# A change to a kernel

A Trainium2 kernel in raw Bass. Each change is traced through the code before it is run; then its result is given, and at the end why.

## The inputs

The reference program's inputs, by name, type and shape:

~~~text
x: float32 [32, 64, 1024]
itok_B_78_3631: int32 [32]
itok_B_0_23: int32 [32]
L0_cond_log_dt: float32 [64]
L0_cond_C: float32 [64, 64, 2]
L0_cond_log_A_real: float32 [64, 64]
L0_cond_A_imag: float32 [64, 64]
L0_cond_D: float32 [64]
L1_cond_W: float32 [1024, 1024]
L1_cond_b: float32 [1024]
L1_cond_lora_As: float32 [32, 1024, 16]
L1_cond_lora_Bs: float32 [32, 16, 1024]
~~~

## The kernel

This version passes the check below. Parts that the changes do not touch are left out, as marked.

~~~python
from contextlib import ExitStack
import concourse.bass as bass
from concourse import mybir
ALU = mybir.AluOpType
ACT = mybir.ActivationFunctionType
AX_X = mybir.AxisListType.X
F32 = mybir.dt.float32
F32R = mybir.dt.float32r
I32 = mybir.dt.int32
P = 128
B, H, L = 32, 64, 1024
N = 64
Q = 128
ND = L // Q
G = 8
NG = H // G
R = 16
SLOTS = 32
NT = B // 2
WARM = 16
PI = 3.141592653589793
TWO_PI = 6.2831850
ROUND = 12582912.0
# ... lines 24 to 26 left out
NJ = Q + 1
MA, MB = 8, 16
C_J, C_EYE, C_M2, C_OFF, C_OFFX, C_LPOS, C_EXP, C_BM, C_SEL, C_END = (
    0, 129, 257, 321, 322, 323, 331, 355, 483, 485)
def constants():
    import numpy as np
    c = np.zeros((P, C_END), np.float32)
    p = np.arange(P)
# ... lines 35 to 47 left out
def conv_then_lora(nc, xT, xB, par, dvec, lens, slots, wT, bias2, loraA, loraB, consts, out):
    kpad = nc.dram_tensor("kpad", [2, G, 2 * Q], F32, kind="Internal").ap()
    with ExitStack() as ctx:
        def sb(name, shape, dt=F32, stack=ctx):
            return stack.enter_context(nc.sbuf_tensor(name, shape, dt))
        def sem(name):
            return ctx.enter_context(nc.semaphore(name))
# ... lines 55 to 59 left out
        before = ExitStack()
# ... lines 61 to 63 left out
        cst = sb("cst", [P, C_END])
# ... lines 65 to 67 left out
        KB = 3 * 32 + 2
# ... lines 69 to 71 left out
        bias_in, bias_hi = scratch[ones_rows, ND - 1, :], scratch[ones_rows, ND - 2, :]
        one = ExitStack()
        modes = sb("modes", [P, H + G, MB + MA], stack=one)
        mag = sb("mag", [P, G, NJ], stack=one)
        turn = sb("turn", [P, G, NJ], stack=one)
        phase = sb("phase", [P, G, NJ], stack=one)
        pows = sb("pows", [P, G, NJ], stack=one)
        vin = sb("vin", [P, G, P], stack=one)
        rot = sb("rot", [P, G, 2, N], stack=one)
        exps, toep, st = [], [], []
        def group_buffers(u):
            exps.append(sb(f"exps{u}", [P, G, Q], stack=one))
            toep.append(sb(f"toep{u}", [P, G, Q], stack=one))
            st.append(sb(f"st{u}", [P, G, ND - 1, B], stack=one))
        group_buffers(0)
        sa = sb("sa", [P, G, B], stack=one)
        sx = sb("sx", [P, G, B], stack=one)
        freq = sb("freq", [P, H + G], stack=one)
        lam_own = sb("lam_own", [P, H], stack=one)
        lam_cross = sb("lam_cross", [P, H], stack=one)
        coef = sb("coef", [P, H + G, 2], stack=one)
        len_sb = sb("len_sb", [P, B], I32, stack=one)
        d_sb = sb("d_sb", [G, NG], stack=one)
        kcol = sb("kcol", [P, G], stack=one)
        krow = sb("krow", [G, Q], stack=one)
        group_buffers(1)
        prm = exps[1][:].rearrange("p g j -> p (g j)")[:, 0:5 * H].rearrange("p (k h) -> p k h", k=5)
        zero = toep[1][0:2 * G, 0, :]
        one.close()
        two = ExitStack()
        a_raw = [sb(f"a_raw{u}", [P, 2, P], stack=two) for u in range(2)]
        b_raw = [sb(f"b_raw{u}", [2 * R, L], stack=two) for u in range(2)]
        xt = [sb(f"xt{u}", [P, ND, 2, H], stack=two) for u in range(2)]
        a_f = [sb(f"a_f{u}", [P, ND, 2 * R], stack=two) for u in range(2)]
        h_sum = sb("h_sum", [2 * R, P], stack=two)
        h_f32 = sb("h_f32", [2 * R, P], stack=two)
        zt = sb("zt", [P, ND, 2, H], stack=two)
# ... lines 109 to 114 left out
        psU = ctx.enter_context(nc.psum_tensor("psU", [P, G, 256], F32))
        psY = ctx.enter_context(nc.psum_tensor("psY", [P, 2, 512], F32))
        psV = ctx.enter_context(nc.psum_tensor("psV", [P, 2, 512], F32))
# ... lines 118 to 122 left out
        zeros_stored = sem("zeros_stored")
        k_stored = sem("k_stored")
        toep_ready = [sem(f"toep_ready{u}") for u in range(2)]
        dve_step = sem("dve_step")
# ... lines 127 to 133 left out
        whole_ready = sem("whole_ready")
        frac_ready = sem("frac_ready")
        sin_ready = sem("sin_ready")
        modes_ready = sem("modes_ready")
        mag_ready = sem("mag_ready")
        coef_ready = sem("coef_ready")
        rot_ready = sem("rot_ready")
        exps_ready = sem("exps_ready")
        fwd_ready = sem("fwd_ready")
        v_made = sem("v_made")
        v_ready = sem("v_ready")
        u_ready = sem("u_ready")
        kcol_ready = sem("kcol_ready")
        k_turned = sem("k_turned")
        krow_ready = sem("krow_ready")
        scan_step = sem("scan_step")
        crossed = sem("crossed")
        u_copied = sem("u_copied")
        pool_step = sem("pool_step")
        two_c = sem("two_c")
        y_ready = sem("y_ready")
        y_taken = sem("y_taken")
        mask_ready = sem("mask_ready")
        w_eye = sem("w_eye")
        w_hi_ready = sem("w_hi_ready")
        w_lo_ready = sem("w_lo_ready")
# ... lines 160 to 181 left out
        STEPS = 5 * (ND - 2)
        HELPED = ND - 2
        CG = 4
        HS = CG + 4
        EARLY = H - G
        YQ = G // 2
        def scan_base(q):
            return 0 if isinstance(q, int) and q == 0 else q * STEPS - HELPED
        def scan_end(q):
            return scan_base(q) + STEPS - (HELPED if isinstance(q, int) and q in (0, NG - 1) else 0)
        def wait_layer1(eng):
            eng.wait_ge(y_taken, 2 + NG * YQ)
        def fraction(eng, q):
            eng.wait_ge(whole_ready, q + 1)
            eng.tensor_tensor(phase[:], turn[:], phase[:], ALU.subtract).then_inc(frac_ready, 1)
        def powers(eng, q, half):
            eng.wait_ge(sin_ready, q + 1)
            eng.wait_ge(mag_ready, q + 2)
            if not (isinstance(q, int) and q == 0):
                eng.wait_ge(v_made, q * 2 - 2 + half + 1)
                eng.wait_ge(fwd_ready, q * 2 - 2 + half + 1)
            rows = slice(4 * half, 4 * half + 4)
            eng.tensor_tensor(pows[:, rows, :], phase[:, rows, :], mag[:, rows, :],
                              ALU.mult).then_inc(exps_ready, 1)
        def rotation(eng, q):
            if not (isinstance(q, int) and q == 0):
                eng.wait_ge(v_made, q * 2)
            else:
                eng.wait_ge(coef_ready, 4)
            eng.tensor_tensor(rot[:].rearrange("p c a n -> p (c a) n"),
                               cst[:, C_M2:C_M2 + N].unsqueeze(1).to_broadcast([P, 2 * G, N]),
                               coef[:, bass.ds(q * G, G), :].rearrange("p c a -> p (c a)").unsqueeze(2)
                               .to_broadcast([P, 2 * G, N]), ALU.mult).then_inc(rot_ready, 1)
        block = ctx.enter_context(nc.Block())
        @block.sync
        def _(sp):
            def load_x(g, u):
                sp.dma_start(x[:, bass.ds(g * G, G), :], xT[:, bass.ds(g * G, G), :]).then_inc(in_x[u], 16)
            def load_w(g):
                sp.dma_start(w_raw[:, bass.ds(g, 1), :], wT[:, bass.ds(g, 1), :]).then_inc(in_w, 16)
            def toeplitz(q, u):
                sp.wait_ge(krow_ready, q * 2 + 2)
                sp.dma_start(kpad[u, :, Q:2 * Q], krow[:]).then_inc(k_stored, 16)
                sp.wait_ge(k_stored, q * 16 + 16)
                if not isinstance(q, int) or q > 1:
                    sp.wait_ge(y_ready, q * YQ - YQ)
                src = bass.AP(tensor=kpad.tensor, offset=u * G * 2 * Q + 1, ap=[[1, P], [2 * Q, G], [1, Q]])
                sp.dma_start(toep[u][:], src).then_inc(toep_ready[u], 16)
            sp.dma_start(prm, par).then_inc(in_par, 16)
            sp.dma_start(len_sb[:], lens).then_inc(in_small, 16)
            sp.dma_start(d_sb[:], dvec).then_inc(in_small, 16)
            sp.dma_start(slot_ids[:], slots).then_inc(in_small, 16)
            load_x(0, 0)
            sp.wait_ge(zeros_made, 1)
            sp.dma_start(kpad[:, :, 0:Q].rearrange("u c q -> (u c) q"), zero).then_inc(zeros_stored, 16)
            load_x(1, 1)
            load_w(0)
            sp.wait_ge(zeros_stored, 16)
            toeplitz(0, 0)
            def group(g, u, i, more_x=True):
                if more_x:
                    sp.wait_ge(in_x[u], i * 16 + 16)
                    load_x(g + 2, u)
                sp.wait_ge(in_w, g * 16 + 16)
                load_w(g + 1)
                toeplitz(g + 1, 1 - u)
# ... lines 248 to 253 left out
            def load_xt(t, u):
                sp.dma_start(xt[u][:].rearrange("p d b h -> p (d b h)"), xB[bass.ds(t * P, P), :]).then_inc(in_xt[u], 16)
            def load_ab(t, u):
                for k in range(2):
                    s = sp.value_load(slot_ids[0:1, bass.ds(t * 2 + k, 1)], min_val=0, max_val=SLOTS - 1)
                    sp.dma_start(a_raw[u][:, k, :],
                                 loraA[bass.ds(s, 1)].rearrange("s p f -> (s p) f")).then_inc(in_a[u], 16)
                    sp.dma_start(b_raw[u][R * k:R * k + R, :],
                                 loraB[bass.ds(s, 1)].rearrange("s r f -> (s r) f")).then_inc(in_b[u], 16)
            sp.wait_ge(mag_ready, NG + 2)
            sp.wait_ge(sin_ready, NG + 1)
            for u in range(2):
                load_xt(u, u)
                load_ab(u, u)
            def tile(t, u, last=False):
                if not last:
                    sp.wait_ge(a_ready, t + 1)
                    sp.wait_ge(b_ready, t + 1)
                    load_ab(t + 2, u)
                    sp.wait_ge(h_ready, t + 1)
                    load_xt(t + 2, u)
                for half in range(2):
                    sp.wait_ge(out_taken, t * 2 + 4 + half + 1)
                    cols = slice(512 * half, 512 * half + 512)
                    sp.dma_start(out[bass.ds(t * P, P), cols], res[u][:, cols]).then_inc(out_stored[u], 16)
            with sp.Fori(0, NT // 2 - 1) as i:
                for u in range(2):
                    tile(i * 2 + u, u)
            for u in range(2):
                tile(NT - 2 + u, u, last=True)
            for u in range(2):
                sp.wait_ge(out_stored[u], 32 * (NT // 2 + 1))
        @block.tensor
        def _(pe):
            def make_v(q):
                pe.wait_ge(rot_ready, q + 1)
                for half in range(2):
                    pe.wait_ge(exps_ready, q * 2 + half + 1)
                    if not (isinstance(q, int) and q == 0):
                        pe.wait_ge(v_ready, q * 2 - 2 + half + 1)
                        if half == 0:
                            pe.wait_ge(krow_ready, q * 2)
                    for k in range(4):
                        c = 4 * half + k
                        mm = pe.matmul(psV[:, half, k * P:(k + 1) * P], pows[:, c, 0:Q],
                                       rot[:, c, :, :].rearrange("p a n -> p (a n)"), start=True, stop=True)
                    mm.then_inc(v_made, 1)
            def inject(q, u, i):
                pe.wait_ge(in_x[u], i * 16 + 16)
                for half in range(2):
                    pe.wait_ge(v_ready, q * 2 + half + 1)
                    if not (isinstance(q, int) and q == 0):
                        pe.wait_ge(u_copied, q * 2 - 2 + half + 1)
                    if isinstance(q, int) and q == 2 and half == 0:
                        pe.wait_ge(y_taken, 2 + YQ)
                    for k in range(4):
                        c = 4 * half + k
                        mm = pe.matmul(psU[:, c, 0:(ND - 1) * B], vin[:, c, :],
                                       x[:, bass.ds(q * G + c, 1), 0:(ND - 1) * B].rearrange("p a f -> p (a f)"),
                                       start=True, stop=True)
                    mm.then_inc(u_ready, 1)
            def turn_k(q):
                pe.wait_ge(kcol_ready, q + 1)
                pe.matmul(psV[0:G, 0, 0:Q], kcol[:], cst[:, C_EYE:C_EYE + Q],
                          start=True, stop=True).then_inc(k_turned, 1)
            def outputs_apart(g, u, i):
                pe.wait_ge(toep_ready[u], i * 16 + 16)
                pe.wait_ge(u_copied, 4 if g == 0 else 2 * NG)
                for c in range(G):
                    pe.matmul(psU[:, c, :], toep[u][:, c, :], x[:, g * G + c, :], start=(c % 2 == 0), stop=False)
                pe.wait_ge(fwd_ready, g * 2 + 2)
                pe.wait_ge(scan_step, scan_end(g))
                for c in range(G):
                    mm = pe.matmul(psU[:, c, B:256], exps[u][:, c, :],
                                   st[u][:, c, :, :].rearrange("p d b -> p (d b)"), start=False, stop=(c % 2 == 1))
                    if c % 2 == 1:
                        mm.then_inc(y_ready, 1)
            def outputs(g, u, i):
                for r in range(YQ):
                    pe.wait_ge(y_taken, g * YQ + r + 1)
                    for k in range(2):
                        c = 2 * r + k
                        if c == 0:
                            pe.wait_ge(toep_ready[u], i * 16 + 16)
                        pe.matmul(psY[:, r % 2, k * 256:(k + 1) * 256], toep[u][:, c, :],
                                  x[:, bass.ds(g * G + c, 1), :].rearrange("p a f -> p (a f)"),
                                  start=True, stop=False)
                        if c % 4 == 0:
                            pe.wait_ge(fwd_ready, g * 2 + c // 4 + 1)
                        if c == 0:
                            pe.wait_ge(scan_step, scan_end(g))
                        mm = pe.matmul(psY[:, r % 2, k * 256 + B:(k + 1) * 256], exps[u][:, c, :],
                                       st[u][:, c, :, :].rearrange("p d b -> p (d b)"), start=False, stop=True)
                    mm.then_inc(y_ready, 1)
            pe.wait_ge(in_small, 64)
            pe.wait_ge(lam_args, 1)
            for _ in range(WARM):
                pe.matmul(psV[:, 0, 0:256], cst[:, C_EYE:C_EYE + P], cst[:, 0:256], start=True, stop=True)
            make_v(0)
            inject(0, 0, 0)
            turn_k(0)
            make_v(1)
            inject(1, 1, 0)
            turn_k(1)
            def group(g, u, i):
                if isinstance(g, int) and g == 0:
                    outputs_apart(g, u, i)
                else:
                    outputs(g, u, i)
                make_v(g + 2)
                inject(g + 2, u, i + 1)
                turn_k(g + 2)
            for u in range(2):
                group(u, u, 0)
            with pe.Fori(1, 3) as i:
                for u in range(2):
                    group(i * 2 + u, u, i)
            outputs(6, 0, 3)
            outputs_apart(7, 1, 3)
            pe.wait_ge(bias_ready, 2)
            pe.wait_ge(ones_made, 2)
            def tile(t, u):
                acc = psU[:, 4 * u:4 * u + 4, :].rearrange("p a f -> p (a f)")
                pe.wait_ge(xs_lo_ready, t + 1)
                pe.wait_ge(a_ready, t + 1)
                for c in range(ND):
                    k = c % CG
                    mm = pe.matmul(psY[32 * k:32 * k + 2 * R, u, 0:P], a_f[u][:, c, :],
                                   xt[u][:, c, :, :].rearrange("p b h -> p (b h)"),
                                   start=(c < CG), stop=(c >= ND - CG))
                mm.then_inc(h_ready, 1)
                pe.wait_ge(w_lo_ready, NG)
                pe.wait_ge(out_taken, t * 2 + 2)
                for half in range(2):
# ... lines 388 to 395 left out
                    pe.matmul(acc[:, cols], h_stk[u][:, :], b_stk[u][:, cols],
                              start=False, stop=True).then_inc(out_ready, 1)
            with pe.Fori(0, NT // 2) as i:
                for u in range(2):
                    tile(i * 2 + u, u)
        @block.scalar
        def _(act):
            def turns(q, part=range(G)):
                if isinstance(q, int) and q == 0:
                    act.wait_ge(in_small, 64)
                    act.wait_ge(freq_ready, 2)
                else:
                    act.wait_ge(frac_ready, q)
                for c in part:
                    a = act.activation(turn[:, c, :], cst[:, C_J:C_J + NJ], ACT.Identity,
                                       bias=cst[:, C_OFF:C_OFF + 1], scale=freq[:, bass.ds(q * G + c, 1)])
                if c == G - 1:
                    a.then_inc(turn_ready, 1)
            def sines(q):
                act.wait_ge(frac_ready, q + 1)
                act.activation(phase[:], phase[:], ACT.Sin, scale=TWO_PI).then_inc(sin_ready, 1)
            def forward(q, u):
                for half in range(2):
                    act.wait_ge(exps_ready, q * 2 + half + 1)
                    if half == 0 and not isinstance(q, int):
                        act.wait_ge(y_ready, q * YQ - YQ)
                    rows = slice(4 * half, 4 * half + 4)
                    act.activation(exps[u][:, rows, :], pows[:, rows, 1:NJ],
                                   ACT.Copy).then_inc(fwd_ready, 1)
            def copy_v(q):
                for half in range(2):
                    act.wait_ge(v_made, q * 2 + half + 1)
                    if not (isinstance(q, int) and q == 0):
                        act.wait_ge(u_ready, q * 2 - 2 + half + 1)
                        act.wait_ge(kcol_ready, q)
                    act.activation(vin[:, 4 * half:4 * half + 4, :].rearrange("p c s -> p (c s)"),
                                   psV[:, half, :], ACT.Copy).then_inc(v_ready, 1)
            def copy_u(q, u, halves=(0, 1)):
                for half in halves:
                    act.wait_ge(u_ready, q * 2 + half + 1)
                    if half == 0 and not isinstance(q, int):
                        act.wait_ge(y_ready, q * YQ - YQ)
                    rows = slice(4 * half, 4 * half + 4)
                    act.activation(st[u][:, rows, :, :].rearrange("p c d b -> p c (d b)"),
                                   psU[:, rows, 0:(ND - 1) * B], ACT.Copy).then_inc(u_copied, 1)
            def k_rows(q):
                act.wait_ge(k_turned, q + 1)
                if not (isinstance(q, int) and q == 0):
                    act.wait_ge(k_stored, q * 16)
                act.activation(krow[:, 1:Q], psV[0:G, 0, 1:Q], ACT.Copy).then_inc(krow_ready, 1)
                act.activation(krow[:, 0:1], psV[0:G, 0, 0:1], ACT.Identity,
                               bias=d_sb[:, bass.ds(q, 1)]).then_inc(krow_ready, 1)
            def split_w(g):
                act.wait_ge(w_eye, g + 1)
                act.activation(w_hi[:, bass.ds(g, 1), :], w_raw[:, bass.ds(g, 1), :],
                               ACT.Copy).then_inc(w_hi_ready, 1)
            def take_y(g, r):
                act.wait_ge(y_ready, g * YQ + r + 1)
                y = psY[:, r % 2, :].rearrange("p (a f) -> p a f", a=2)
                if isinstance(g, int) and g in (0, NG - 1):
                    y = psU[:, 2 * r:2 * r + 2, :]
                act.activation(x[:, bass.ds(g * G + 2 * r, 2), :], y, ACT.Copy).then_inc(y_taken, 1)
            act.dma_start(cst[:], consts).then_inc(in_small, 16)
            act.dma_start(bias_in, bias2).then_inc(in_bias, 16)
            act.wait_ge(in_bias, 16)
            act.activation(b_stk[0][ones_rows, :], bias_in, ACT.Copy).then_inc(bias_step, 1)
            act.wait_ge(in_small, 64)
            act.wait_ge(bias_step, 1)
            act.activation(bias_hi, b_stk[0][ones_rows, :].bitcast(F32), ACT.Identity,
                           scale=cst[ones_rows, C_SEL:C_SEL + 1]).then_inc(bias_step, 1)
            act.activation(bias_in, bias_in, ACT.Identity,
                           scale=cst[ones_rows, C_SEL + 1:C_SEL + 2]).then_inc(bias_step, 1)
            tmp = st[1][:].rearrange("p g d b -> p (g d b)")
            act.wait_ge(rates_ready, 2)
            act.activation(tmp[:, 4 * H:5 * H], tmp[:, 2 * H:3 * H], ACT.Tanh, scale=0.5).then_inc(act_param, 1)
            act.activation(tmp[:, 5 * H:6 * H], tmp[:, 2 * H:3 * H], ACT.Exp, scale=float(Q)).then_inc(act_param, 1)
            turns(0, range(G // 2, G))
            act.wait_ge(lam_args, 1)
            act.activation(modes[:, 0:H, :], modes[:, 0:H, :], ACT.Exp).then_inc(modes_ready, 1)
            act.wait_ge(lam_args, 2)
            act.activation(tmp[:, 8 * H:12 * H], tmp[:, 8 * H:12 * H], ACT.Sin, scale=TWO_PI).then_inc(act_param, 1)
            sines(0)
            turns(1)
            forward(0, 0)
            copy_v(0)
            sines(1)
            copy_u(0, 0)
            k_rows(0)
            forward(1, 1)
            copy_v(1)
            sines(2)
            copy_u(1, 1)
            def group(g, u):
                k_rows(g + 1)
                split_w(g)
                parts = ((0, 8, 8, 8, 8) if isinstance(g, int) and g == 0 else (0, 1, 4, 7, 8))
                for r in range(YQ):
                    if parts[r + 1] > parts[r]:
                        turns(g + 3, range(parts[r], parts[r + 1]))
                    take_y(g, r)
                copy_v(g + 2)
                forward(g + 2, u)
                copy_u(g + 2, u, (0,))
                if isinstance(g, int) and g == 0:
                    copy_u(g + 2, u, (1,))
                    sines(g + 3)
                else:
                    sines(g + 3)
                    copy_u(g + 2, u, (1,))
            group(0, 0)
            act.wait_ge(bias_ready, 1)
            act.activation(b_stk[1][ones_rows, :], b_stk[0][ones_rows, :].bitcast(F32), ACT.Copy).then_inc(bias_ready, 1)
            group(1, 1)
            with act.Fori(1, 3) as i:
# ... lines 510 to 517 left out
            def split_x(t, u):
                act.wait_ge(out_ready, t * 2 + 2)
                act.wait_ge(x1_ready, t)
                act.activation(xs_hi[u][:].rearrange("p d f -> p (d f)"),
                               xt[u][:].rearrange("p d b h -> p (d b h)"), ACT.Copy).then_inc(xs_hi_ready, 1)
            def gather_a(t, u, i):
                act.wait_ge(in_a[u], i * 32 + 32)
                act.activation(a_f[u][:].rearrange("p c (k r) -> p c k r", k=2),
                               a_raw[u][:].rearrange("p k (c r) -> p c k r", r=R), ACT.Copy).then_inc(a_ready, 1)
            def take(t, u, i):
                for half in range(2):
                    act.wait_ge(out_ready, t * 2 + 4 + half + 1)
                    if half == 0:
                        act.wait_ge(out_stored[u], i * 32 + 32)
                    act.activation(res[u][:, 512 * half:512 * half + 512],
                                   psU[:, 4 * u + 2 * half:4 * u + 2 * half + 2, :].rearrange("p a f -> p (a f)"),
                                   ACT.Copy).then_inc(out_taken, 1)
            def split_first(rows, count):
                act.wait_ge(x1_first, count)
                act.activation(xs_hi[0][:].rearrange("p d (b h) -> p d b h", b=2)[:, :, :, rows],
                               xt[0][:, :, :, rows], ACT.Copy).then_inc(first_hi, 1)
            gather_a(0, 0, 0)
            take_y(7, 1)
# ... lines 541 to 555 left out
        def _(dve):
            count = [0]
            def step(ins):
                mark(ins)
                dve.wait_ge(dve_step, count[0])
            def mark(ins):
                count[0] += 1
                ins.then_inc(dve_step, 1)
            tmp = st[1][:].rearrange("p g d b -> p (g d b)")
            def col(k, n=1):
                return tmp[:, k * H:(k + n) * H]
            def whole(q):
                dve.wait_ge(turn_ready, q + 1)
                if not (isinstance(q, int) and q == 0):
                    dve.wait_ge(exps_ready, q * 2)
                dve.tensor_scalar(phase[:], turn[:], ROUND, -ROUND, ALU.add, ALU.add).then_inc(whole_ready, 1)
            def sum_k(q):
                dve.wait_ge(v_ready, q * 2 + 2)
                if not (isinstance(q, int) and q == 0):
                    dve.wait_ge(k_turned, q)
                dve.tensor_reduce(kcol[:], vin[:, :, 0:N], AX_X, ALU.add).then_inc(kcol_ready, 1)
            def scan(q, u, fillers, helped=False):
                base = scan_base(q)
                size = 4 if helped else 5
                fillers = list(fillers)
                def fill():
                    piece = fillers.pop(0) if fillers else None
                    if piece:
                        piece[0](*piece[1:])
                s = st[u]
                own = lam_own[:, bass.ds(q * G, G)].unsqueeze(2).to_broadcast([P, G, B])
                cross = lam_cross[:, bass.ds(q * G, G)].unsqueeze(2).to_broadcast([P, G, B])
                dve.wait_ge(u_copied, q * 2 + 2)
                if not (isinstance(q, int) and q == 0):
                    dve.wait_ge(scan_step, base)
                for d in range(1, ND - 1):
                    done = base + size * (d - 1)
                    if d > 1:
                        fill()
                        dve.wait_ge(scan_step, done)
                    dve.tensor_tensor(sa[:], s[:, :, d - 1, :], own, ALU.mult).then_inc(scan_step, 1)
                    dve.tensor_tensor(sx[0:N], s[N:P, :, d - 1, :], cross[N:P], ALU.mult).then_inc(scan_step, 1)
                    if not helped:
                        dve.tensor_tensor(sx[N:P], s[0:N, :, d - 1, :], cross[0:N], ALU.mult).then_inc(scan_step, 1)
                    dve.wait_ge(scan_step, done + 1)
                    dve.tensor_tensor(s[:, :, d, :], s[:, :, d, :], sa[:], ALU.add).then_inc(scan_step, 1)
                    fill()
                    dve.wait_ge(scan_step, done + size - 1)
                    if helped:
                        dve.wait_ge(crossed, (HELPED if q else 0) + d)
                    dve.tensor_tensor(s[:, :, d, :], s[:, :, d, :], sx[:], ALU.add).then_inc(scan_step, 1)
                while fillers:
                    fill()
# ... lines 609 to 633 left out
            dve.wait_ge(rates_ready, 2)
            dve.tensor_scalar(freq[:, 0:H], theta, 1.0 / (2 * PI), None, ALU.mult).then_inc(freq_ready, 1)
            dve.tensor_scalar(are, ea, -1.0, None, ALU.mult).then_inc(freq_ready, 1)
            dve.wait_ge(in_small, 64)
            jm = cst[:, C_EXP:C_EXP + MA + MB].unsqueeze(1).to_broadcast([P, H, MA + MB])
# ... lines 639 to 647 left out
            step(dve.tensor_tensor(args[:, 0:3 * H], args[:, 0:3 * H], wh, ALU.subtract))
            dve.tensor_scalar(args[:, 3 * H:4 * H], args[:, 2 * H:3 * H], 0.5, None, ALU.mult).then_inc(lam_args, 1)
            om, em1 = col(15), col(16)
            dve.wait_ge(act_param, 1)
# ... lines 652 to 665 left out
            mark(dve.tensor_tensor(sq, s_half, s_half, ALU.mult))
            step(dve.scalar_tensor_tensor(ni, em1, 1.0, s_th, ALU.add, ALU.mult))
            step(dve.tensor_scalar(cosm, sq, -2.0, 1.0, ALU.mult, ALU.add))
            step(dve.tensor_tensor(cosm, em1, cosm, ALU.mult))
            step(dve.scalar_tensor_tensor(nr, sq, -2.0, cosm, ALU.mult, ALU.add))
            mark(dve.tensor_tensor(m1, nr, wr, ALU.mult))
            mark(dve.tensor_tensor(m2, ni, wi, ALU.mult))
            mark(dve.tensor_tensor(m3, nr, wi, ALU.mult))
            step(dve.tensor_tensor(m4, ni, wr, ALU.mult))
            dve.tensor_tensor(coef[0:N, 0:H, 0], m1[0:N, :], m2[0:N, :], ALU.subtract).then_inc(coef_ready, 1)
            dve.tensor_tensor(coef[0:N, 0:H, 1], m3[0:N, :], m4[0:N, :], ALU.add).then_inc(coef_ready, 1)
            dve.tensor_tensor(coef[N:P, 0:H, 0], m3[N:P, :], m4[N:P, :], ALU.add).then_inc(coef_ready, 1)
            dve.tensor_tensor(coef[N:P, 0:H, 1], m2[N:P, :], m1[N:P, :], ALU.subtract).then_inc(coef_ready, 1)
            rotation(dve, 0)
            whole(1)
            fraction(dve, 1)
            dve.tensor_tensor(lam_own[:], s_own, eq, ALU.mult).then_inc(lam_ready, 1)
            dve.tensor_tensor(lam_cross[:], s_cross, eq, ALU.mult).then_inc(lam_ready, 1)
            dve.tensor_tensor(mask[:], cst[:, C_LPOS:C_LPOS + ND].unsqueeze(2).to_broadcast([P, ND, B]),
                              len_sb[:].unsqueeze(1).to_broadcast([P, ND, B]), ALU.is_lt).then_inc(mask_ready, 1)
            rotation(dve, 1)
            powers(dve, 1, 0)
            powers(dve, 1, 1)
            sum_k(0)
            whole(2)
            fraction(dve, 2)
            dve.wait_ge(lam_ready, 2)
            scan(0, 0, [None, None, None, None, None, (sum_k, 1)], helped=True)
            def group(g, u):
                scan(g + 1, 1 - u, [None] * 5 + [(whole, g + 3)] + [None] * 3 + [(sum_k, g + 2)])
            for u in range(2):
                group(u, u)
            with dve.Fori(1, 3) as i:
                for u in range(2):
                    group(i * 2 + u, u)
            scan(7, 1, [], helped=True)
            def x1_early(rows, n, taken):
                dve.wait_ge(y_taken, taken)
                z = x[:].rearrange("p h (d b) -> p d b h", b=B)[:, :, 0:2, rows]
                m = mask[:, :, 0:2].unsqueeze(3).to_broadcast([P, ND, 2, rows.stop - rows.start])
                dve.tensor_tensor(zt[:, :, :, rows], z, m, ALU.mult).then_inc(first_masked, 1)
                dve.wait_ge(in_xt[0], 16)
                dve.wait_ge(first_masked, n)
                dve.tensor_tensor(xt[0][:, :, :, rows], xt[0][:, :, :, rows], zt[:, :, :, rows],
                                  ALU.add).then_inc(x1_first, 1)
            def low_early(rows, n, last=False):
                dve.wait_ge(first_hi, n)
                ins = dve.tensor_tensor(xs_lo[0][:].rearrange("p d (b h) -> p d b h", b=2)[:, :, :, rows],
                                        xt[0][:, :, :, rows],
                                        xs_hi[0][:].bitcast(F32).rearrange("p d (b h) -> p d b h", b=2)[:, :, :, rows],
                                        ALU.subtract)
                if last:
                    ins.then_inc(xs_lo_ready, 1)
            def make_x1(t, u, i):
                z = x[:].rearrange("p h (d b) -> p d b h", b=B)[:, :, bass.ds(t * 2, 2), :]
                m = mask[:, :, bass.ds(t * 2, 2)].unsqueeze(3).to_broadcast([P, ND, 2, H])
                dve.tensor_tensor(zt[:], z, m, ALU.mult).then_inc(z_masked, 1)
                dve.wait_ge(in_xt[u], i * 16 + 16)
                dve.wait_ge(z_masked, t)
                dve.tensor_tensor(xt[u][:].rearrange("p d b h -> p (d b h)"),
                                  xt[u][:].rearrange("p d b h -> p (d b h)"),
                                  zt[:].rearrange("p d b h -> p (d b h)"), ALU.add).then_inc(x1_ready, 1)
            def low_x(t, u):
                dve.wait_ge(xs_hi_ready, t)
                dve.tensor_tensor(xs_lo[u][:].rearrange("p d f -> p (d f)"),
                                  xt[u][:].rearrange("p d b h -> p (d b h)"),
                                  xs_hi[u][:].rearrange("p d f -> p (d f)").bitcast(F32),
                                  ALU.subtract).then_inc(xs_lo_ready, 1)
            def stack_b(t, u, i):
                dve.wait_ge(in_b[u], i * 32 + 32)
                dve.wait_ge(out_ready, t * 2 + 2)
                dve.tensor_copy(b_stk[u][0:32, :], b_raw[u][:]).then_inc(b_hi_ready, 1)
                dve.tensor_copy(b_stk[u][32:64, :], b_raw[u][:]).then_inc(b_hi_ready, 1)
                dve.wait_ge(b_hi_ready, t * 2 + 2)
                dve.tensor_tensor(b_stk[u][64:96, :], b_raw[u][:], b_stk[u][0:32, :].bitcast(F32),
                                  ALU.subtract).then_inc(b_ready, 1)
            def stack_h(t, u):
# ... lines 743 to 746 left out
                for k in range(1, CG):
                    dve.wait_ge(h_step, t * HS + k)
                    dve.tensor_tensor(h, psY[32 * k:32 * k + 32, u, 0:P], h, ALU.add).then_inc(h_step, 1)
                dve.wait_ge(h_step, t * HS + CG)
                dve.tensor_tensor(h_f32[:], h, own, ALU.mult).then_inc(h_step, 1)
# ... lines 752 to 774 left out
        def _(pool):
            def magnitude(q):
                if not (isinstance(q, int) and q == 0):
                    pool.wait_ge(exps_ready, q * 2)
                else:
                    pool.wait_ge(modes_ready, 1)
                t = modes[:, bass.ds(q * G, G), :]
                pool.tensor_tensor(mag[:, :, 1:NJ].rearrange("p c (m n) -> p c m n", m=MA),
                                   t[:, :, MB:MB + MA].unsqueeze(3).to_broadcast([P, G, MA, MB]),
                                   t[:, :, 0:MB].unsqueeze(2).to_broadcast([P, G, MA, MB]),
                                   ALU.mult).then_inc(mag_ready, 1)
            def eye_w(g):
                pool.wait_ge(in_w, g * 16 + 16)
                d = w_raw[:, bass.ds(g, 1), bass.ds(g * Q, Q)]
                pool.tensor_tensor(d, d, cst[:, C_EYE:C_EYE + P].unsqueeze(1), ALU.add).then_inc(w_eye, 1)
            def low_w(g):
                pool.wait_ge(w_hi_ready, g + 1)
                pool.tensor_tensor(w_lo[:, bass.ds(g, 1), :], w_raw[:, bass.ds(g, 1), :], w_hi[:, bass.ds(g, 1), :].bitcast(F32),
                                   ALU.subtract).then_inc(w_lo_ready, 1)
# ... lines 794 to 799 left out
            def first_turns(q, part, done):
                for c in part:
                    ins = pool.tensor_scalar(turn[:, c, :], cst[:, C_J:C_J + NJ], freq[:, q * G + c:q * G + c + 1],
                                             cst[:, C_OFF:C_OFF + 1], ALU.mult, ALU.add)
                ins.then_inc(done, 1)
            def help_scan(q, u):
                pool.wait_ge(lam_ready, 2)
                pool.wait_ge(u_copied, q * 2 + 2)
                cross = lam_cross[0:N, q * G:q * G + G].unsqueeze(2).to_broadcast([N, G, B])
                for d in range(1, ND - 1):
                    if scan_base(q) + 4 * (d - 1) > 0:
                        pool.wait_ge(scan_step, scan_base(q) + 4 * (d - 1))
                    pool.tensor_tensor(sx[N:P], st[u][0:N, :, d - 1, :], cross, ALU.mult).then_inc(crossed, 1)
# ... lines 813 to 815 left out
            def col(k):
                return tmp[:, k * H:(k + 1) * H]
# ... lines 818 to 821 left out
            pool.wait_ge(pool_step, 6)
            pool.tensor_tensor(col(22), col(22), col(23), ALU.add).then_inc(two_c, 1)
            pool.tensor_tensor(col(24), col(24), col(25), ALU.add).then_inc(two_c, 1)
            pool.tensor_tensor(col(26), col(26), col(27), ALU.subtract).then_inc(two_c, 1)
            magnitude(0)
# ... lines 827 to 837 left out
            def group(g):
                powers(pool, g + 2, 0)
                powers(pool, g + 2, 1)
                magnitude(g + 3)
                low_w(g)
                fraction(pool, g + 3)
                if isinstance(g, int) and g == 0:
                    pool.wait_ge(bias_step, 3)
                    pool.wait_ge(frac_ready, 4)
                    pool.tensor_tensor(b_stk[0][ones_rows, :], bias_hi, bias_in, ALU.add).then_inc(bias_ready, 1)
                    pool.wait_ge(bias_ready, 1)
                eye_w(g + 1)
                rotation(pool, g + 3)
# ... lines 851 to 855 left out
            eye_w(7)
            pool.wait_ge(w_eye, NG)
            help_scan(7, 1)
            pool.wait_ge(crossed, 2 * HELPED)
            low_w(6)
            low_w(7)
def kernel(**inputs):
    import numpy as np
    import concourse.bacc as bacc
    from concourse.bass_utils import run_bass_kernel_spmd
    a = {k: np.asarray(v) for k, v in inputs.items()}
    both = lambda m: np.concatenate([m, m], axis=0)
    ld = np.broadcast_to(a["L0_cond_log_dt"][None, :], (P, H))
    c = a["L0_cond_C"]
    arrays = {
        "xT": np.ascontiguousarray(a["x"].reshape(B, H, ND, Q)[..., ::-1].transpose(3, 1, 2, 0)
                                   .reshape(Q, H, ND * B)),
        "xB": np.ascontiguousarray(a["x"].reshape(NT, 2, H, ND, Q).transpose(0, 4, 3, 1, 2)
                                   .reshape(NT * Q, ND * 2 * H)),
        "par": np.ascontiguousarray(np.stack(
            [ld, both(a["L0_cond_log_A_real"].T), both(a["L0_cond_A_imag"].T),
             both(c[:, :, 0].T), both(c[:, :, 1].T)], axis=1)),
        "dvec": np.ascontiguousarray(a["L0_cond_D"].reshape(NG, G).T),
        "lens": np.ascontiguousarray(np.broadcast_to(a["itok_B_78_3631"][None, :], (P, B))),
        "slots": np.ascontiguousarray(a["itok_B_0_23"][None, :]),
        "wT": np.ascontiguousarray(a["L1_cond_W"].T.reshape(ND, Q, L).transpose(1, 0, 2)),
        "bias2": np.ascontiguousarray(np.broadcast_to(a["L1_cond_b"][None, :], (2, L))),
        "loraA": np.ascontiguousarray(a["L1_cond_lora_As"].reshape(SLOTS, ND, Q, R).transpose(0, 2, 1, 3)
                                      .reshape(SLOTS, Q, ND * R)),
        "loraB": np.ascontiguousarray(a["L1_cond_lora_Bs"]),
        "consts": constants(),
    }
    nc = bacc.Bacc("TRN2", target_bir_lowering=False, num_devices=1)
    args = [nc.dram_tensor(n, v.shape, mybir.dt.from_np(v.dtype), kind="ExternalInput").ap()
            for n, v in arrays.items()]
    out = nc.dram_tensor("out", (B * H, L), F32, kind="ExternalOutput").ap()
    conv_then_lora(nc, *args, out)
    r = run_bass_kernel_spmd(nc, [arrays], core_ids=[0])
    return r.results[0]["out"].reshape(B, H, L)
~~~

## The check

Each version is built for the chip and then run in the instruction-level simulator with its race detector on. The run must end, and the outputs must be finite and agree with the reference within bounds. A version can fail by a data race, a semaphore race, a deadlock, NaN or inf, wrong values, a read of memory that it has not written, or a refusal by the build. The simulator fills memory that was never written with NaN and refuses most reads of bytes that still belong to an earlier tile. The race detector takes semaphore waits and drains, with what follows from them, as order. Queue order serves between TensorE's matmuls and transposes, except in the row-tile case below; on another engine it does not order a compute instruction's write after an earlier compute instruction's read, whatever the distance. It also counts as data races, when nothing orders them, two engines on one PSUM bank and 32-partition quadrant, reads included; two matmuls from different row tiles of one tiling mode into one bank and quadrant; and two Pool instructions in which different Q7 cores both read or both write the same 16 partitions, the cores being counted from each operand's start partition. A wait on an engine's compute instruction covers its earlier compute instructions. Most reads of SBUF or PSUM bytes last written under another tensor's name are refused, padding included.

## Change 1, to the kernel above

~~~diff
--- before.py
+++ after.py
@@ -3,7 +3,6 @@
 from concourse import mybir
 ALU = mybir.AluOpType
 ACT = mybir.ActivationFunctionType
-AX_X = mybir.AxisListType.X
 F32 = mybir.dt.float32
 F32R = mybir.dt.float32r
 I32 = mybir.dt.int32
@@ -91,9 +90,9 @@
         lam_cross = sb("lam_cross", [P, H], stack=one)
         coef = sb("coef", [P, H + G, 2], stack=one)
         len_sb = sb("len_sb", [P, B], I32, stack=one)
-        d_sb = sb("d_sb", [G, NG], stack=one)
-        kcol = sb("kcol", [P, G], stack=one)
-        krow = sb("krow", [G, Q], stack=one)
+        d_sb = sb("d_sb", [P, NG, 2], stack=one)
+        coef_re = sb("coef_re", [P, G], stack=one)
+        krow = sb("krow", [P, 2, Q], stack=one)
         group_buffers(1)
         prm = exps[1][:].rearrange("p g j -> p (g j)")[:, 0:5 * H].rearrange("p (k h) -> p k h", k=5)
         zero = toep[1][0:2 * G, 0, :]
@@ -143,8 +142,8 @@
         v_made = sem("v_made")
         v_ready = sem("v_ready")
         u_ready = sem("u_ready")
-        kcol_ready = sem("kcol_ready")
-        k_turned = sem("k_turned")
+        k_made = sem("k_made")
+        coef_re_ready = sem("coef_re_ready")
         krow_ready = sem("krow_ready")
         scan_step = sem("scan_step")
         crossed = sem("crossed")
@@ -200,6 +199,7 @@
             if not (isinstance(q, int) and q == 0):
                 eng.wait_ge(v_made, q * 2 - 2 + half + 1)
                 eng.wait_ge(fwd_ready, q * 2 - 2 + half + 1)
+                eng.wait_ge(k_made, q)
             rows = slice(4 * half, 4 * half + 4)
             eng.tensor_tensor(pows[:, rows, :], phase[:, rows, :], mag[:, rows, :],
                               ALU.mult).then_inc(exps_ready, 1)
@@ -220,8 +220,9 @@
             def load_w(g):
                 sp.dma_start(w_raw[:, bass.ds(g, 1), :], wT[:, bass.ds(g, 1), :]).then_inc(in_w, 16)
             def toeplitz(q, u):
-                sp.wait_ge(krow_ready, q * 2 + 2)
-                sp.dma_start(kpad[u, :, Q:2 * Q], krow[:]).then_inc(k_stored, 16)
+                sp.wait_ge(krow_ready, q * 3 + 3)
+                sp.dma_start(kpad[u, :, Q:2 * Q].rearrange("(s k) j -> k s j", s=2),
+                             krow[0:P:32]).then_inc(k_stored, 16)
                 sp.wait_ge(k_stored, q * 16 + 16)
                 if not isinstance(q, int) or q > 1:
                     sp.wait_ge(y_ready, q * YQ - YQ)
@@ -292,7 +293,7 @@
                     if not (isinstance(q, int) and q == 0):
                         pe.wait_ge(v_ready, q * 2 - 2 + half + 1)
                         if half == 0:
-                            pe.wait_ge(krow_ready, q * 2)
+                            pe.wait_ge(krow_ready, q * 3)
                     for k in range(4):
                         c = 4 * half + k
                         mm = pe.matmul(psV[:, half, k * P:(k + 1) * P], pows[:, c, 0:Q],
@@ -312,10 +313,16 @@
                                        x[:, bass.ds(q * G + c, 1), 0:(ND - 1) * B].rearrange("p a f -> p (a f)"),
                                        start=True, stop=True)
                     mm.then_inc(u_ready, 1)
-            def turn_k(q):
-                pe.wait_ge(kcol_ready, q + 1)
-                pe.matmul(psV[0:G, 0, 0:Q], kcol[:], cst[:, C_EYE:C_EYE + Q],
-                          start=True, stop=True).then_inc(k_turned, 1)
+            def make_k(q):
+                pe.wait_ge(exps_ready, q * 2 + 2)
+                pe.wait_ge(v_ready, q * 2 + 1)
+                pe.wait_ge(coef_re_ready, q + 1)
+                for c in range(G):
+                    k, slot = 32 * (c % 4), c // 4
+                    mm = pe.matmul(psV[k:k + 32, 0, slot * Q:(slot + 1) * Q],
+                                   coef_re[:, c:c + 1].to_broadcast([P, 32]),
+                                   pows[:, c, 0:Q], start=True, stop=True)
+                mm.then_inc(k_made, 1)
             def outputs_apart(g, u, i):
                 pe.wait_ge(toep_ready[u], i * 16 + 16)
                 pe.wait_ge(u_copied, 4 if g == 0 else 2 * NG)
@@ -351,10 +358,10 @@
                 pe.matmul(psV[:, 0, 0:256], cst[:, C_EYE:C_EYE + P], cst[:, 0:256], start=True, stop=True)
             make_v(0)
             inject(0, 0, 0)
-            turn_k(0)
+            make_k(0)
             make_v(1)
             inject(1, 1, 0)
-            turn_k(1)
+            make_k(1)
             def group(g, u, i):
                 if isinstance(g, int) and g == 0:
                     outputs_apart(g, u, i)
@@ -362,7 +369,7 @@
                     outputs(g, u, i)
                 make_v(g + 2)
                 inject(g + 2, u, i + 1)
-                turn_k(g + 2)
+                make_k(g + 2)
             for u in range(2):
                 group(u, u, 0)
             with pe.Fori(1, 3) as i:
@@ -427,7 +434,6 @@
                     act.wait_ge(v_made, q * 2 + half + 1)
                     if not (isinstance(q, int) and q == 0):
                         act.wait_ge(u_ready, q * 2 - 2 + half + 1)
-                        act.wait_ge(kcol_ready, q)
                     act.activation(vin[:, 4 * half:4 * half + 4, :].rearrange("p c s -> p (c s)"),
                                    psV[:, half, :], ACT.Copy).then_inc(v_ready, 1)
             def copy_u(q, u, halves=(0, 1)):
@@ -438,13 +444,20 @@
                     rows = slice(4 * half, 4 * half + 4)
                     act.activation(st[u][:, rows, :, :].rearrange("p c d b -> p c (d b)"),
                                    psU[:, rows, 0:(ND - 1) * B], ACT.Copy).then_inc(u_copied, 1)
+            def take_coef(q):
+                if isinstance(q, int) and q == 0:
+                    act.wait_ge(coef_ready, 4)
+                act.activation(coef_re[:], coef[:, bass.ds(q * G, G), 0], ACT.Copy).then_inc(coef_re_ready, 1)
             def k_rows(q):
-                act.wait_ge(k_turned, q + 1)
+                act.wait_ge(k_made, q + 1)
                 if not (isinstance(q, int) and q == 0):
                     act.wait_ge(k_stored, q * 16)
-                act.activation(krow[:, 1:Q], psV[0:G, 0, 1:Q], ACT.Copy).then_inc(krow_ready, 1)
-                act.activation(krow[:, 0:1], psV[0:G, 0, 0:1], ACT.Identity,
-                               bias=d_sb[:, bass.ds(q, 1)]).then_inc(krow_ready, 1)
+                rows = psV[:, 0, 0:2 * Q].rearrange("p (s j) -> p s j", s=2)
+                act.activation(krow[:, :, 1:Q], rows[:, :, 1:Q], ACT.Copy).then_inc(krow_ready, 1)
+                for slot in range(2):
+                    act.activation(krow[:, slot, 0:1], rows[:, slot, 0:1], ACT.Identity,
+                                   bias=d_sb[:, bass.ds(q, 1), slot]).then_inc(krow_ready, 1)
+                take_coef(q + 1)
             def split_w(g):
                 act.wait_ge(w_eye, g + 1)
                 act.activation(w_hi[:, bass.ds(g, 1), :], w_raw[:, bass.ds(g, 1), :],
@@ -476,6 +489,7 @@
             act.activation(tmp[:, 8 * H:12 * H], tmp[:, 8 * H:12 * H], ACT.Sin, scale=TWO_PI).then_inc(act_param, 1)
             sines(0)
             turns(1)
+            take_coef(0)
             forward(0, 0)
             copy_v(0)
             sines(1)
@@ -569,11 +583,6 @@
                 if not (isinstance(q, int) and q == 0):
                     dve.wait_ge(exps_ready, q * 2)
                 dve.tensor_scalar(phase[:], turn[:], ROUND, -ROUND, ALU.add, ALU.add).then_inc(whole_ready, 1)
-            def sum_k(q):
-                dve.wait_ge(v_ready, q * 2 + 2)
-                if not (isinstance(q, int) and q == 0):
-                    dve.wait_ge(k_turned, q)
-                dve.tensor_reduce(kcol[:], vin[:, :, 0:N], AX_X, ALU.add).then_inc(kcol_ready, 1)
             def scan(q, u, fillers, helped=False):
                 base = scan_base(q)
                 size = 4 if helped else 5
@@ -686,13 +695,12 @@
             rotation(dve, 1)
             powers(dve, 1, 0)
             powers(dve, 1, 1)
-            sum_k(0)
             whole(2)
             fraction(dve, 2)
             dve.wait_ge(lam_ready, 2)
-            scan(0, 0, [None, None, None, None, None, (sum_k, 1)], helped=True)
+            scan(0, 0, [], helped=True)
             def group(g, u):
-                scan(g + 1, 1 - u, [None] * 5 + [(whole, g + 3)] + [None] * 3 + [(sum_k, g + 2)])
+                scan(g + 1, 1 - u, [None] * 5 + [(whole, g + 3)])
             for u in range(2):
                 group(u, u)
             with dve.Fori(1, 3) as i:
@@ -875,7 +883,7 @@
         "par": np.ascontiguousarray(np.stack(
             [ld, both(a["L0_cond_log_A_real"].T), both(a["L0_cond_A_imag"].T),
              both(c[:, :, 0].T), both(c[:, :, 1].T)], axis=1)),
-        "dvec": np.ascontiguousarray(a["L0_cond_D"].reshape(NG, G).T),
+        "dvec": np.ascontiguousarray(np.repeat(a["L0_cond_D"].reshape(NG, 2, 4).transpose(2, 0, 1), 32, axis=0)),
         "lens": np.ascontiguousarray(np.broadcast_to(a["itok_B_78_3631"][None, :], (P, B))),
         "slots": np.ascontiguousarray(a["itok_B_0_23"][None, :]),
         "wT": np.ascontiguousarray(a["L1_cond_W"].T.reshape(ND, Q, L).transpose(1, 0, 2)),
~~~

### Trace

1. The hunks, in order.
 - `AX_X` goes.
 - `d_sb` becomes [P, NG, 2], `kcol` becomes `coef_re` [P, G], and `krow` becomes [P, 2, Q].
 - `kcol_ready` and `k_turned` become `k_made` and `coef_re_ready`.
 - `powers` gains a wait on `k_made`.
 - `toeplitz` waits `q * 3 + 3` and stores `krow[0:P:32]`.
 - `make_v` waits `krow_ready, q * 3`.
 - `make_k` replaces `turn_k`: eight matmuls into psV bank 0.
 - `copy_v` drops its `kcol_ready` wait.
 - `take_coef` is new, and `k_rows` has three activations plus `take_coef(q + 1)`.
 - `take_coef(0)` follows `turns(1)`.
 - `sum_k` and its fillers go.
 - `dvec` is reshaped on the host.

2. Names and space. `kcol`, `AX_X`, `sum_k`, `turn_k` and their semaphores have no remaining printed use. Growth in stack `one` is 32 + 512 = 544 bytes per partition. The allocations on `ctx` are partly left out, so no total can be formed.

3. Aliasing with stack `two`. In `one`, modes ends at 6912, mag at 11040, turn at 15168, phase at 19296, pows at 23424 and vin at 27520. None of these move. In `two`, a_raw, b_raw and xt end at 18432, a_f at 20480, h_f32 at 21504 and zt at 25600. So a_f and zt lie over pows, which has a new late reader, `make_k(7)`. Can they be written first? `outputs(6, 0, 3)` follows `make_k(7)` on PE, and its last `y_ready` precedes group 6's last `y_taken`, for which the first zt write waits, so zt writes are ordered. For `gather_a(0, 0, 0)` on ScalarE, `k_rows(7)` must wait `k_made` 8, and `toeplitz(7)` needs that call's increments before group 7's output can exist. `gather_a` stands directly before `take_y(7, 1)`; its exact predecessors are left out. The early SP loads stop at 18432, below pows. Group 1's buffers only move upwards, away from `two`.

4. Operands of `make_k`. The stationary operand is `coef_re[:, c:c + 1].to_broadcast([P, 32])`: 128 partitions, 32 columns of step 0. The moving operand is `pows[:, c, 0:Q]`, 128 columns. Both are F32. The output is at partitions 0, 32, 64 or 96, columns 0–127 or 128–255: one bank, 32 rows. The Trainium skill (TensorE) makes an output's start partition its column tile, and these are legal starts. The tile step's `psY[32 * k:32 * k + 2 * R, ...]` has the same shape, with F32 `a_f`. All contract over 128 rows, so there is one row tile and no row-tile conflict.

5. Flags. For c = 4, `start=True` clears the written-bits of quadrant 0 of bank 0, where c = 0 wrote columns 0–127. The Trainium skill (PSUM) says that bits, not data, are cleared; no later matmul accumulates on c = 0's result. Closed.

6. psV bank 0 by turns. `make_v(q)` half 0 writes it; `copy_v` half 0 reads it and makes v_ready 2q+1; `make_k` waits `v_ready, q * 2 + 1`. `k_rows(q)` reads all 128 rows and columns 0–255 after k_made q+1; eight tiles filled exactly that area. `make_v(q+1)` waits `krow_ready` 3(q+1), all three reads. For q = 0, 3, 7 the numbers are 3, 12, 24 increments after `k_rows(q)`. `copy_v` half 1 may still be reading, but that is bank 1. No collision is left.

7. `coef_re`. `take_coef(0)` waits `coef_ready, 4`, covering all four DVE writes. `make_k(q)` waits `coef_re_ready, q + 1`. The overwrite by `take_coef(q + 1)` sits in `k_rows(q)` after `act.wait_ge(k_made, q + 1)`, so all reads are complete. Can coef_re_ready overrun, so that `make_k(q)` sees the next values? The next write needs `make_k(q)` finished. Closed.

8. The last call: `k_rows(7)` runs `take_coef(8)`, reading coef[:, 64:72, 0]. The buffer has 72 entries, so bounds hold. Printed setup writes fill 0:H only; is the tail written? SP waits `mag_ready, NG + 2` and `sin_ready, NG + 1`, so group index 8 is processed, and Pool's `group(g)` with `magnitude(g + 3)` also runs `rotation(pool, g + 3)` = rotation(8), reading coef[:, 64:72]. The passing version therefore already reads that tail, so it has a writer in left-out setup lines. ScalarE reaches it after many waits on later DVE and Pool work, which cover earlier instructions.

9. pows and vin. `powers(q)` overwrites pows after `k_made, q`, meaning `make_k(q-1)` is done, beside v_made and fwd_ready. With `sum_k` gone, vin's only reader is `inject`; `copy_v(q)` still waits u_ready for the matching half.

10. Deadlock at the start. ScalarE: `turns(1)`, `take_coef(0)` (coef_ready 4 comes before `rotation(dve, 0)`), `forward(0, 0)`, `copy_v(0)`, `sines(1)`, `copy_u(0, 0)`, `k_rows(0)`. PE: `make_v(0)`, `inject(0)`, `make_k(0)`, needing exps_ready 2, v_ready 1 and coef_re_ready 1, all earlier. DVE `powers(1)` then gets k_made 1 and sin_ready 2. `make_v(1)` needs krow_ready 3 from `k_rows(0)`. No cycle.

11. Middle trip, g = 3. Pool `powers(5)` needs k_made 5 from `make_k(4)`, in PE's group(2). That needs coef_re_ready 5 from `take_coef(4)` at the end of `k_rows(3)`, in ScalarE's group(2), which needs `make_k(3)` of PE's group(1). Everything points backwards. At the end `make_k(7)` needs `take_coef(7)` from `k_rows(6)`.

12. The store. `krow[0:P:32]` is [4, 2, 128] over partitions 0, 32, 64, 96, stepped in dim 0 as the Trainium skill (DMA) requires of partitions. The destination `(s k) j -> k s j` gives row 4s + k; `make_k` puts c at k = c % 4, slot = c // 4. They match. `k_rows` overwrites krow only after `k_stored, q * 16`. kpad[u]'s earlier read by toeplitz(q-2) is covered because `make_k(q)` follows `outputs(q-2)`, which waited on toep_ready.

13. D. The host array [4, 8, 2] repeated by 32 has D[8q + 4·slot + k] in partitions 32k to 32k+31. The bias `d_sb[:, bass.ds(q, 1), slot]` is [P, 1] and is added at j = 0 only. Correct.

14. Algebra. Formerly kcol[s, c] = Σp pows[p,c,s]·coef[p,c,0]·Σn M2[p,n], then an identity transpose. The new result equals it when each M2 row sums to 1. C_M2's values are left out. Could it carry a factor 2? Pool's `two_c` points to doubling inside C, and the four coef writes already contain the signs (re, im, im, −re), so a plain stacked identity fits.

15. Removed DVE waits. `scan` still waits u_copied and scan_step; `whole` still waits turn_ready and exps_ready. A shorter filler list is handled by `if fillers`. `copy_u(1, 1)` over tmp still follows DVE setup through exps_ready from `powers(1)`.

16. Weighing. No certain fault appears. The riskiest access is `make_k` writing psV bank 0 between ScalarE reads, closed by `pe.wait_ge(v_ready, q * 2 + 1)` and `pe.wait_ge(krow_ready, q * 3)`. The remaining doubts are unseen M2 values and SBUF slack. The forecast is a pass.

Verdict before the run: it passes the check (chance of passing: 80 in 100).

### Result

The version passed the check.

## Why change 1 passed

A near version deadlocked:

~~~text
DeadlockException: Deadlock detected!
simulate(): machine quiescent with 48 timeline(s) still parked — deadlock:
  core 0 I-1343: parked on SemWait { wait: SyncWait { sync_type: semaphore, id: 129, ant_name: Some("u_ready"), wait_mode: sem_ge_imm, wait_value: Some(1), wait_reg: None }, receive_overhead_ns: 8 }
  core 0 I-2037: parked on SemWait { wait: SyncWait { sync_type: semaphore, id: 130, ant_name: Some("k_made"), wait_mode: sem_ge_imm, wait_value: Some(1), wait_reg: None }, receive_overhead_ns: 7 }
[cut]
~~~

From that version to this one:

~~~diff
--- before.py
+++ after.py
@@ -435,5 +435,5 @@
                     if not (isinstance(q, int) and q == 0):
                         act.wait_ge(u_ready, q * 2 - 2 + half + 1)
-                        act.activation(vin[:, 4 * half:4 * half + 4, :].rearrange("p c s -> p (c s)"),
+                    act.activation(vin[:, 4 * half:4 * half + 4, :].rearrange("p c s -> p (c s)"),
                                    psV[:, half, :], ACT.Copy).then_inc(v_ready, 1)
             def copy_u(q, u, halves=(0, 1)):
~~~

The easiest place to break is the first trip. When the change removes `act.wait_ge(kcol_ready, q)` from `copy_v`, the next line, `act.activation(vin[:, 4 * half:...`, must stay outside `if not (isinstance(q, int) and q == 0):`. Here it does, so `copy_v(0)` makes v_ready 1 and 2.

In the near version that call sits inside the `if`, so at q = 0 `copy_v` waits for v_made but issues no copy. `inject(0, 0, 0)` then stays on `pe.wait_ge(v_ready, q * 2 + half + 1)` with value 1, and PE never reaches `make_k(0)`. The message shows both results. I-1343 waits for u_ready 1, which fits ScalarE in `copy_u(0, 0)`. I-2037 waits for k_made 1, likely DVE in `powers(dve, 1, 0)`, because ScalarE stops before `k_rows(0)`. The rule comes from the code: a wait that no reachable increment can meet never ends.

The new bank traffic is also ordered. `make_k(q)` follows `pe.wait_ge(v_ready, q * 2 + 1)`. All three reads in `k_rows` come before the `make_v(q + 1)` write through `pe.wait_ge(krow_ready, q * 3)`. The re-use of `coef_re` follows `act.wait_ge(k_made, q + 1)`.

On a chip. No chip run of this version is shown, and a pass in the simulator leaves that open.

The trace in hindsight. Step 10 decided it: it runs ScalarE, PE and DVE through the first trip and has v_ready 1 come from `copy_v(0)` before `make_k(0)`, the increment that the near version loses. Steps 6 and 7 close the bank and `coef_re` orders; recounted, three increments per `k_rows` give 3, 12 and 24 after q = 0, 3 and 7. The growth of 32 + 512 = 544 bytes also holds.

Steps 2, 3, 8 and 14 rest partly on left-out lines: the space total, what stands before `take_y(7, 1)`, the writer of `coef[:, 64:72, 0]`, and the values in C_M2. Step 14 is partly a guess from names. The pass settles these doubts for the simulator.

To carry over. When a change deletes the last line of a conditional wait block, check that the instruction after it still runs on the first trip, and follow its increment through every engine that waits for the first value.
